# A change to a kernel

A Trainium2 kernel in raw Bass. Each change is traced through the code before it is run; then its result is given, and at the end why.

## The inputs

From the reference program:

~~~python
kernel_name = 'mk_adj_resnorm_d4_adj_r2_1a0648'
~~~

The reference program's inputs, by name, type and shape:

~~~text
x: float32 [3327, 64]
adj: float32 [3327, 3327]
L0_gnn_weights: float32 [4, 64, 64]
L0_gnn_bias: float32 [64]
L1_gnn_t: float32 [1]
L1_gnn_B: float32 [64, 64]
L1_gnn_W1: float32 [65, 128]
L1_gnn_b1: float32 [128]
L1_gnn_W2: float32 [128, 64]
L1_gnn_b2: float32 [64]
L2_gnn_weight: float32 [64, 64]
L2_gnn_bias: float32 [64]
L3_gnn_weight: float32 [64, 64]
L3_gnn_bias: float32 [64]
~~~

## The kernel

This version passes the check below. Parts that the changes do not touch are left out, as marked.

~~~python
import itertools
import struct
from contextlib import ExitStack
import concourse.bass as bass
from concourse import mybir
F32 = mybir.dt.float32
BF16 = mybir.dt.bfloat16
U16 = mybir.dt.uint16
I32 = mybir.dt.int32
U8 = mybir.dt.uint8
ALU = mybir.AluOpType
ACT = mybir.ActivationFunctionType
AX_X = mybir.AxisListType.X
P = 128
N = 3327
D = 64
NB = (N + P - 1) // P
NP = NB * P
HB = NB // 2
EPS = 1e-5
CHUNKS = [(10, 3), (3, 4), (7, 3), (0, 3)]
NC = len(CHUNKS)
PAIRS = NB // 2
CUM = [sum(n for _, n in CHUNKS[:c + 1]) for c in range(NC)]
# ... lines 25 to 30 left out
assert sum(c for _, c in CHUNKS) == HB and NB % 2 == 0
# ... lines 32 to 38 left out
CODES = NB + 1
FIRST_CODES = 14
LATE_STAGES, STAGES = 3, 6
WEIGHT_RING = 6
JOB_ORDER = [6, 7, 0, 1, 2, 3, 4, 5]
PAIRS_IN = {8: 5, 9: 7, 10: 7, 11: 7, 12: 6, 13: 8, 14: 6, 15: 5, 16: 5, 17: 7, 18: 5, 19: 5, 20: 5, 21: 7, 22: 6, 23: 5, 24: 4, 25: 2, 26: 2}
# ... lines 45 to 47 left out
QUARTER = HB * P // 4
HALF_BANKS = [(0, 2, 4, 5), (1, 3, 6, 7)]
NEAR = 0.5
ROOT = 1.39459825
# ... lines 52 to 58 left out
COLS = {}
# ... lines 60 to 66 left out
SLOT = NB * P
# ... lines 68 to 71 left out
ON_VECTOR = (2, 5, 8, 11)
NF = D + 3
KA, KB = 2 * D, D + 16
# ... lines 75 to 84 stand in the diff
BODY = FULL6 * STEP6
XW_GROUPS = [(0, 7), (7, 7), (14, 6), (20, 6)]
def pair_starts(cnt):
    return [0, cnt - 2]
def bf16_parts(v):
    parts = []
    for _ in range(3):
# ... lines 92 to 96 left out
ROOT_PARTS = bf16_parts(struct.unpack("<f", struct.pack("<f", ROOT))[0])
def gnn_kernel(nc, a_blocks, xt, x_nat, wx, early, consts, few, late, tri, out):
    with ExitStack() as ctx:
        def sb(name, shape, dt=F32):
            return ctx.enter_context(nc.sbuf_tensor(name, shape, dt))
        def sem(name):
            return ctx.enter_context(nc.semaphore(name))
        slots = sb("slots", [P, HB * SLOT])
        REGION = NB * D
        work = sb("work", [P, 5 * REGION])
        cst = sb("cst", [P, NCONST])
        few_sb = sb("few_sb", [P, 3])
        tri_sb = sb("tri_sb", [P, 2, P], BF16)
        wide_base = sb("wide_base", [P, 4 * P], U8)
        late_base = sb("late_base", [P, 3 * P], U8)
        codes = nc.dram_tensor("codes", (JOBS, P, CODES * 4 * P), U8, kind="Internal").ap()
        stats = sb("stats", [P, HB, 6])
        small = sb("small", [P, 8, NB])
        cols = sb("cols", [P, 12])
        neg_rs = sb("neg_rs", [P, NB])
        flag_i = sb("flag_i", [1, 1], I32)
        banks = ctx.enter_context(nc.psum_tensor("banks", [P, 8, 512], F32))
        hbias = cols[:, 9:10]
        base_bias = cols[:, 2:3]
        def const(name, rows=P):
            a, b = COLS[name]
            return cst[0:rows, a:b]
        ident = const("ident")
# ... lines 125 to 129 left out
        def words(a, n):
            return work[:, a:a + n]
# ... lines 132 to 135 left out
        def rows(n, h, s0, cnt):
# ... lines 137 to 139 left out
        X0, T1, X2 = -1, 1, 3
# ... lines 141 to 143 left out
        at = 3 * REGION + 3 * D
# ... lines 145 to 151 left out
        own, late_codes = 3 * REGION, REGION + 896
        spl_at = {11: own, 7: own + 192, 4: 768, 0: 1056, 24: own + 576, 17: own + 864, 20: own + 1152, 13: late_codes}
        assert 9 * D == 576 and SPL_W == 96 and 1152 + 4 * SPL_W <= REGION and 1056 + 4 * SPL_W <= REGION
        def split_of(j, cnt=1):
            first = max(b for b in spl_at if b <= j)
            return words(spl_at[first] + (j - first) * SPL_W, cnt * SPL_W).bitcast(BF16).rearrange("p (j c) -> p j c", c=3 * D)
        def steps_between(m):
            done = [range(k * HB + s0, k * HB + s0 + cnt) for k in range(2) for s0, cnt in CHUNKS][:m + 1]
# ... lines 160 to 166 left out
        stage = [words(own + 576 + 256 * n, 256).bitcast(U8) for n in range(LATE_STAGES)] + \
# ... lines 168 to 171 left out
        def stage_of(pair):
            return pair % STAGES if pair < LATE_PAIRS else (pair - LATE_PAIRS) % LATE_STAGES
        def stored_from(n, pairs):
            return 16 * sum(stage_of(pair) == n for pair in range(pairs))
        assert 896 + 768 <= REGION
        def base_of(job):
            c = job % NC
            if job < NC:
# ... lines 180 to 193 stand in the diff
        nf = words(0, NB * D).rearrange("p (b c) -> p b c", c=D)
        at = NB * (D + 1)
        v3 = words(at, REGION).rearrange("p (b c) -> p b c", c=D)
        at += REGION
        ot = words(at, 512)
        agg = words(at + 512, 4 * D).rearrange("p (b c) -> p b c", c=D)
        agg_flat = words(at + 512, 4 * D)
        tmp6 = words(at + 768, 4 * D).rearrange("p (b c) -> p b c", c=D)
        aggt = words(at + 1024, 2 * P)
        parts = words(at + 1280, NB * 6).bitcast(BF16).rearrange("p (b c) -> p b c", c=12)
        assert 1280 + NB * 6 <= 1440 and at + 1952 <= (X2 + 1) * REGION
        x3 = blocks(X2)
        stats6 = words(at + 1440, NB * 6).rearrange("p (b c) -> p b c", c=6)
        SQUARES_AT = at + 1952
        at = (X2 + 1) * REGION - NLATE
        assert SQUARES_AT + FINALS[0][1] * D <= at
        late_sb, lw3, lb3 = words(at, NLATE), words(at, 2 * D), words(at + 2 * D, D)
        t8 = SLOTS6 * SLOT
        ua, ub, va, vb = (slots[0:k, t8 + n * SLOT // 2:t8 + (n + 1) * SLOT // 2].bitcast(BF16)
                          for n, k in enumerate((KA, KB, KA, KB)))
# ... lines 214 to 222 stand in the diff
        sq = [pair_at(t8 + 4 * SLOT + 1024 * n) for n in range(2)]
        assert 1024 * S_PAIRS <= 2 * SLOT
        gen = [slots[:, t8 + 512 * n:t8 + 512 * (n + 1)] for n in range(12)]
        gen_s = gen[11]
        ut, vt, vt2 = (slots[0:NF, t8 + (2 + n) * SLOT:t8 + (3 + n) * SLOT] for n in range(3))
        gu = words(NB * (D + 1), NB * NF).rearrange("p (b c) -> p b c", c=NF)
# ... lines 229 to 232 left out
        l_ld = sem("late_weights_loaded")
# ... lines 234 to 243 left out
        prod = sem("chunk_product_done")
        y_rdy = sem("product_in_sbuf")
        bk = sem("product_turned_back")
        freed = sem("chunk_read")
        link = sem("vector_chain")
        ln_c = sem("norm_chain")
        ve = sem("variance_ready")
        rt = sem("root_ready")
        t4, c4, h4, a4, y4 = (sem(f"comm_{n}") for n in ("turned", "turned_in_sbuf", "hidden", "tanh", "read"))
# ... lines 253 to 263 left out
        el = [sem(f"codes_loaded_{part}") for part in ("early", "late")]
        fa = sem("decoded_by_act")
        fv = sem("decoded_by_vector")
        w_used = sem("weights_used")
        c5 = sem("decay_sum_in_sbuf")
        o5 = sem("decay_out")
        y5 = sem("decay_out_read")
        pm_t = sem("deviation_ready")
        pm_r = sem("deviation_turned")
        fl_i = sem("flag_ready")
# ... lines 274 to 280 stand in the diff
        mul_v = sem("times_a_vector")
        mul_p = sem("times_a_pool")
        s_used = sem("s_pairs_used")
        g_done = sem("general_forms_done")
        t_rdy = sem("general_weights_before_a")
# ... lines 286 to 300 left out
        def pairs_of(n):
            first = sum(count for at, count in PAIRS_IN.items() if at < n)
            return list(range(first, first + PAIRS_IN.get(n, 0)))
        def ring_free(eng, u):
            v = u - WEIGHT_RING
            if v < 0:
                if u == WEIGHT_RING - 1:
                    eng.wait_ge(prod, 7 * NC + 3)
# ... lines 309 to 312 left out
        def _(sp):
# ... lines 314 to 332 left out
            for c in range(NC):
                sp.wait_ge(prod, 2 * NC + c + 1)
# ... lines 335 to 341 left out
            for c in range(NC):
                sp.wait_ge(prod, 4 * NC + c + 1)
# ... lines 344 to 350 left out
            for c in range(NC):
                sp.wait_ge(prod, 6 * NC + c + 1)
# ... lines 353 to 355 left out
            def load_codes(half, e):
                first, n = e * FIRST_CODES, code_n[e]
                for c in range(NC):
                    w = CHUNKS[c][1] * P
                    src = codes[NC * (1 - half) + c][:, first * w:(first + n) * w]
                    if c == WIDE:
                        sp.dma_start(code_wide[e], src.rearrange("p (t w) -> p t w", w=w)).then_inc(el[e], 16)
                    else:
                        sp.dma_start(code_narrow[e][:, NARROW.index(c), :, :], src.rearrange("p (t w) -> p t w", w=w)).then_inc(el[e], 16)
            sp.wait_ge(prod, 7 * NC + 1)
            for n in range(STAGES):
# ... lines 367 to 377 stand in the diff
                sp.wait_ge(fa, CODES if e else FIRST_CODES)
                sp.wait_ge(fv, 2 * (CODES if e else FIRST_CODES))
                load_codes(1, e)
                if e == 0:
                    load_rows(3, 0)
            sp.wait_ge(y5, 4)
            sp.dma_start(late_sb, late).then_inc(l_ld, 16)
            wide = slots[:, 0:SLOTS6 * SLOT].rearrange("p (t w) -> p t w", t=2)
            with sp.Fori(2, FULL6) as t:
                sp.wait_ge(a_used, t - 1)
                src = a_blocks[0:FULL6 * STEP6].rearrange("(t b) q p w -> t p (b q) w", b=STEP6)
                sp.dma_start(wide[:, t % 2].rearrange("p (b w) -> p b w", b=STEP6 * RUNS), src[t]).then_inc(ld6, 16)
# ... lines 390 to 392 left out
            first = 0 if FULL6 % 2 == 0 else STEP6
# ... lines 394 to 413 left out
        def over_chunks(eng, body):
            body(0, 0, STEP6, True, STEP6)
            with eng.Fori(0, FULL6 // 2 - 1) as pair:
                body(pair * 2 + 1, 1, STEP6, False, STEP6)
# ... lines 418 to 425 stand in the diff
        def step6(q):
            t, h = divmod(q, PAIRS)
            return t, h, STEP6 if t < FULL6 else REST6
        def form_pair(q, w):
            b = 2 + 2 * (q % FORM_PAIRS)
            return banks[:, b:b + 2, 0:w]
# ... lines 432 to 437 left out
        def _(pool):
            with pool.Fori(0, 5) as g:
                for s in SLOT_ORDER:
                    pool.wait_ge(ld[s], 16 * g + 16)
                    pool.sem_inc(arrived, 1)
# ... lines 443 to 448 stand in the diff
                for q in range(TOTAL6):
                    t, h, cnt = step6(q)
# ... lines 451 to 465 left out
        def _(pe):
            pe.wait_ge(x_ld, 32)
            pe.wait_ge(w_r, 1)
            for n, (b0, cnt) in enumerate(XW_GROUPS):
                for b in range(b0, b0 + cnt):
                    last = pe.matmul(banks[:, 4 + n, (b - b0) * D:(b - b0 + 1) * D], xt_sb[:, b * P:(b + 1) * P], w0,
                                     start=True, stop=True)
                last.then_inc(xw_ps, 1)
            def product(n, c, chunk, all_arrived, operand, order, ready, between):
                s0, cnt = chunk
                pe.wait_ge(arrived, all_arrived)
                pe.wait_ge(y_rdy, n + 1)
                for h in range(PAIRS):
                    if h in between:
                        between[h]()
                    for side in range(2):
# ... lines 482 to 484 left out
                        last = pe.matmul(banks[side * D:(side + 1) * D, c % 2, 0:cnt * P], operand[:, order[at], :],
                                         a_slot[:, s0:s0 + cnt, order[at], :], start=(h == 0), stop=(h == PAIRS - 1))
                last.then_inc(prod, 1)
            def back(n, c, turn):
# ... lines 489 to 491 left out
                for i in range(CHUNKS[c][1]):
                    last = pe.matmul(banks[:, 2 + c % 2, i * w:(i + 1) * w], yt[c % 2][:, i * P:(i + 1) * P],
# ... lines 494 to 559 left out
            def sum4(m, c):
# ... lines 561 to 563 left out
                for i in range(CHUNKS[c][1]):
                    o = banks[:, 6 + c % 2, i * (D + 1):(i + 1) * (D + 1)]
                    pe.matmul(o, yt[c % 2][:, i * P:(i + 1) * P], const("btp"), start=True, stop=False)
                    last = pe.matmul(o[:, 0:D], ht[:, i * P:(i + 1) * P], const("w2"), start=False, stop=True)
# ... lines 568 to 579 left out
            def neighbours(half, t):
                if not half and t in splits_at:
                    pe.wait_ge(spl_rdy, splits_at[t])
                if t == 0:
                    pe.wait_ge(y_rdy, 8 * NC + 1 + half)
                    pe.wait_ge(y4, 2 * NC + 1 + half)
                    pe.wait_ge(c4, 2 * NC + 1)
                    pe.wait_ge(a4, 2 * NC + 1)
                u = half * CODES + t
                pe.wait_ge(fa, u + 1)
                pe.wait_ge(fv, 2 * u + 2)
# ... lines 591 to 593 left out
            def low_parts(half, steps):
                for n, bank in enumerate(HALF_BANKS[half]):
                    for t in steps:
                        side = t % 2
                        last = pe.matmul(banks[side * D:(side + 1) * D, bank, 0:QUARTER], split_of(NB - t)[:, 0, 2 * D:3 * D],
                                         wt[(half * CODES + t) % WEIGHT_RING][:, n * QUARTER:(n + 1) * QUARTER],
                                         start=False, stop=(t >= CODES - 2))
                last.then_inc(w_used, 1)
            def out5(half):
                pe.wait_ge(c5, 4 * (half + 1))
                for n, (b0, cnt) in enumerate(OUT5):
                    for b in range(b0, b0 + cnt):
# ... lines 606 to 612 stand in the diff
                    for step in steps:
                        neighbours(half, step)
# ... lines 615 to 623 stand in the diff
            pe.wait_ge(fl_i, 1)
            fast = pe.value_load(flag_i[0:1, 0:1], min_val=0, max_val=1)
            def aggregate(bank, cnt, jb, s):
                side = jb % 2
                return pe.matmul(banks[side * D:(side + 1) * D, bank, 0:cnt * P], nf[:, jb, :], s[:, 0:cnt * P],
                                 start=(jb < 2), stop=(jb >= NB - 2))
            def back6(t, cnt, bank):
                pe.wait_ge(e6, t + 3)
                for i in range(cnt):
                    at = i * (D + 1)
                    last = pe.matmul(banks[:, bank, at:at + D + 1], ot[:, i * P:(i + 1) * P], const("unfold"),
                                     start=True, stop=True)
                last.then_inc(b6, 1)
            def turn6(t, cnt, bank):
                pe.wait_ge(z6, t + 1)
                for i in range(cnt // 2):
                    last = pe.transpose(banks[:, bank, i * P:(i + 1) * P], agg_flat[:, i * P:(i + 1) * P], ident)
                last.then_inc(t6, 1)
            def out6(t, cnt, bank):
                pe.wait_ge(c6, t + 1)
                for i in range(cnt // 2):
                    last = pe.matmul(banks[:, bank, i * P:(i + 1) * P], aggt[:, i * P:(i + 1) * P], lw3,
                                     start=True, stop=True)
                last.then_inc(o6, 1)
# ... lines 648 to 651 left out
            def forms(q):
                t, h, cnt = step6(q)
                w = cnt * P
                before = q - FORM_PAIRS
                if before >= 0:
                    if before % PAIRS in ON_VECTOR:
                        pe.wait_ge(mul_v, times_by_vector(before + 1))
                    else:
                        pe.wait_ge(s_rdy, before + 1)
                for u in range(2):
                    jb, o = 2 * h + u, form_pair(q, w)[:, u]
                    pe.matmul(o, ua[:, jb * P:(jb + 1) * P], chunk_of(va, t, w), start=True, stop=False)
                    last = pe.matmul(o, ub[:, jb * P:(jb + 1) * P], chunk_of(vb, t, w), start=False, stop=True)
                last.then_inc(f_done, 1)
            def near(q):
# ... lines 667 to 680 left out
                else:
                    pe.wait_ge(mul_p, times_by_pool(q + 1))
                for u in range(2):
# ... lines 684 to 700 stand in the diff
                for stage in (back6, turn6, out6):
                    stage(FULL6, REST6, FULL6 % 2)
            with pe.Else():
                turned = 0
                for rnd in range(3):
                    pe.wait_ge(nat, rnd + 1)
                    for b0 in range(0, NB, 4):
                        pe.wait_ge(ft_c, turned + 1)
                        for b in range(b0, min(b0 + 4, NB)):
                            last = pe.transpose(banks[0:NF, 4 + turned % RING, (b - b0) * P:(b - b0 + 1) * P],
                                                gu[:, b, :], ident)
                        last.then_inc(ft_t, 1)
                        turned += 1
                pe.wait_ge(ft_c, RING + turned)
                def general(t, par, cnt, first, nxt):
                    for jb in range(NB):
                        pe.wait_ge(t_rdy, t * NB + (jb + RING))
                        for b, v in ((4, vt), (5, vt2)):
                            ins = pe.matmul(banks[:, b, 0:cnt * P], ut[:, jb * P:(jb + 1) * P], chunk_of(v, t, cnt * P),
                                            start=True, stop=True)
                        ins.then_inc(g_done, 1)
# ... lines 722 to 728 left out
                        pe.wait_ge(t_rdy, t * NB + (jb + RING + 1))
# ... lines 730 to 736 left out
        def _(act):
# ... lines 738 to 745 left out
            def root(nb, b0=0):
                act.activation(small[:, 3, b0:b0 + nb], small[:, 2, b0:b0 + nb], ACT.Sqrt).then_inc(rt, 1)
# ... lines 748 to 750 left out
            def store_codes(n, part):
                for pair in pairs_of(n)[part]:
# ... lines 753 to 755 left out
                    act.wait_ge(v_rdy, 2 * pair + 2)
                    to = stage_of(pair)
                    if stored_from(to, pair):
                        act.wait_ge(st_done[to], stored_from(to, pair))
                    act.activation(stage[to][:, 0:2 * w], counts[pair % 3][:, 0:2 * w], ACT.Relu,
                                   bias=cols[:, 3:4], scale=-1.0).then_inc(cv, 1)
                    act.wait_ge(cv, pair + 1)
                    act.dma_start(codes[job][:, (2 * i + 1) * w:(2 * i + 3) * w], stage[to][:, 0:2 * w])\
                        .then_inc(st_done[to], 16)
            for n in range(6 * NC):
                c = n % NC
                if n > 4 * NC:
                    act.wait_ge(ve, n - 4 * NC)
# ... lines 769 to 774 left out
            def turned4(m, c):
                act.wait_ge(t4, m + 1)
                act.copy(xt2, banks[:, 4, 0:2 * P].rearrange("p (q i) -> p q i", i=P)).then_inc(c4, 1)
            def tanh4(m, c):
                w = CHUNKS[c][1] * P
                act.wait_ge(h4, m + 1)
                act.activation(ht[:, 0:w], banks[:, 5, 0:w], ACT.Tanh, bias=hbias).then_inc(a4, 1)
            def decode(u):
                half, t = divmod(u, CODES)
                e, at = divmod(t, FIRST_CODES)
                act.wait_ge(el[e], 64 * (half + 1))
                ring_free(act, u)
                to = wt[u % WEIGHT_RING].bitcast(U16)
                act.activation(to[:, 0:6 * P].rearrange("p (c w) -> p c w", c=2), code_narrow[e][:, 0:2, at, :], ACT.Relu,
                               bias=cols[:, 11:12] if t else base_bias, scale=128.0 if t else -128.0).then_inc(fa, 1)
# ... lines 790 to 796 stand in the diff
                c, n = m % NC, m + 6 * NC
                act.wait_ge(ve, 2 * NC + m)
                root(CHUNKS[(m - 1) % NC][1])
# ... lines 800 to 805 left out
                store_codes(n, slice(None))
            for u in range(3, 2 * CODES):
                half, t = divmod(u, CODES)
                decode(u)
                if u == 5:
                    act.wait_ge(ve, 4 * NC)
# ... lines 812 to 823 stand in the diff
                act.wait_ge(b6, t + 1)
                act.copy(ot[:, 0:cnt * P], banks[:, bank, 0:cnt * P]).then_inc(e6, 1)
            def turned6(t, cnt, bank):
                act.wait_ge(t6, t + 1)
                act.copy(aggt[:, 0:cnt // 2 * P], banks[:, bank, 0:cnt // 2 * P]).then_inc(c6, 1)
            def final_acts(nth):
                b0, nb, transformed = FINALS[nth]
                cols_ = slice(b0, b0 + nb)
                act.wait_ge(y6, transformed)
                act.square(words(SQUARES_AT, nb * D), words(NB * (D + 1) + b0 * D, nb * D)).then_inc(th, 1)
                yield
                act.wait_ge(vr, 2 * nth + 1)
                act.activation(small[:, 1, cols_], small[:, 0, cols_], ACT.Sqrt).then_inc(th, 1)
                yield
                act.wait_ge(vr, 2 * nth + 2)
                act.activation(small[:, 5, cols_], small[:, 4, cols_], ACT.Tanh).then_inc(th, 1)
            def final_root(nth, b0, nb):
                act.wait_ge(ve, 4 * NC + (3 + nth))
# ... lines 842 to 851 left out
            def squares(q):
                t, h, cnt = step6(q)
                w = cnt * P
                act.wait_ge(f_done, q + 1)
                if q >= 2:
                    act.wait_ge(s_rdy, q - 1)
                act.activation(sq[q % 2][:, :, 0:w], form_pair(q, w), ACT.Square, bias=cols[:, 10:11]).then_inc(q_done, 1)
                if t and h == AHEAD6:
                    act.wait_ge(s_used, t * PAIRS)
                    sums6(t - 1, STEP6, (t - 1) % 2)
# ... lines 862 to 873 stand in the diff
                act.wait_ge(s_used, TOTAL6)
                last_acts(FULL6 % 2)
            with act.Else():
                turned = 0
                for dst in (ut, vt, vt2):
                    for b0 in range(0, NB, 4):
                        w = min(4, NB - b0) * P
                        act.wait_ge(ft_t, turned + 1)
                        act.copy(dst[:, b0 * P:b0 * P + w], banks[0:NF, 4 + turned % RING, 0:w]).then_inc(ft_c, 1)
# ... lines 883 to 903 left out
                for _ in final_acts(0):
# ... lines 905 to 908 left out
        def _(dve):
            linked = [0]
            def chain(ins):
# ... lines 912 to 918 stand in the diff
            chain(dve.memset(base_bias, DECODE_BASE))
            chain(dve.memset(cols[:, 3:4], float(CUT)))
            chain(dve.memset(cols[:, 10:11], ROOT - MID))
            dve.wait_ge(x_ld, 32)
            chain(dve.tensor_tensor(w0, w0, wx_sb[:, 1, :], ALU.subtract))
# ... lines 924 to 950 left out
                def step(ins):
                    n[0] += 1
                    ins.then_inc(ln_c, 1)
                    dve.wait_ge(ln_c, base + n[0])
# ... lines 955 to 977 left out
            def stats_of(ap, s0, cnt):
                for s in range(s0, s0 + cnt):
                    last = dve.bn_stats(stats[:, s, :], ap[:, (s - s0) * D:(s - s0 + 1) * D])
                return last
# ... lines 982 to 1081 left out
            for m in range(2 * NC):
# ... lines 1083 to 1091 left out
                early = iter(range(2 * CODES)) if m == 2 * NC - 1 else iter(())
# ... lines 1093 to 1097 left out
                dve.wait_ge(bk, m + (6 * NC + 3))
# ... lines 1099 to 1102 left out
                dve.sem_inc(y4, 1)
# ... lines 1104 to 1110 left out
                first, steps = steps_between(m)
# ... lines 1112 to 1120 left out
                for u in itertools.islice(early, 2):
                    decode(u)
                chain(dve.tensor_copy(parts4[:, :, D:2 * D], d))
                dve.tensor_tensor(parts4[:, :, 2 * D:3 * D], d, parts4[:, :, D:2 * D], ALU.subtract).then_inc(spl_rdy, 1)
                count_codes(m + 6 * NC + 1, slice(None))
            def bias5(half):
                x2 = rows(X2, half, 0, HB)
                chain(dve.tensor_tensor(by_block(x2), by_block(x2), const("lb2").unsqueeze(1).to_broadcast([P, HB, D]), ALU.add))
# ... lines 1129 to 1152 stand in the diff
                chain(dve.tensor_scalar(mean, mean, 0.5, None, ALU.mult))
                chain(dve.tensor_tensor(dif, dif, dif, ALU.mult))
                chain(dve.scalar_tensor_tensor(nrm, dif, D / 4.0, nrm, ALU.mult, ALU.add))
                chain(dve.tensor_scalar(var, nrm, 0.25 / D, EPS / 4, ALU.mult, ALU.add))
                dve.sem_inc(ve, 1)
                yield
                chain(dve.tensor_tensor(x, x, mean.unsqueeze(2).to_broadcast([P, nb, D]), ALU.subtract))
                yield
                dve.wait_ge(rt, 4 * NC + 1 + nth)
                inverse_root(b0, b0 + nb, chain)
                chain(dve.tensor_tensor(nrm, nrm, rec, ALU.mult))
                chain(dve.tensor_tensor(nrm, nrm, rec, ALU.mult))
                yield
                chain(dve.tensor_tensor(x, x, rec.unsqueeze(2).to_broadcast([P, nb, D]), ALU.mult))
            for u in early:
                half, t = divmod(u, CODES)
                decode(u)
                if not half and t in (15, 18):
                    bias5(0 if t == 15 else 1)
# ... lines 1172 to 1187 stand in the diff
            chain(dve.scalar_tensor_tensor(dev, dev, -1.0, dev, ALU.mult, ALU.max))
            chain(dve.tensor_tensor(dev[:, NB - 1:NB], dev[:, NB - 1:NB], const("valid"), ALU.mult))
            dve.tensor_reduce(cols[:, 0:1], dev, AX_X, ALU.max).then_inc(pm_t, 1)
            dve.tensor_scalar(mm, bb, MIN_NORM, None, ALU.max)
            chain(dve.tensor_scalar(deg, neg_rs[:, :], -1.0, 1e-8, ALU.mult, ALU.max))
            dve.reciprocal(beta, bb)
            chain(dve.reciprocal(deg, deg))
            dve.wait_ge(l_ld, 16)
            dve.wait_ge(pm_r, 1)
            chain(dve.tensor_reduce(cols[0:1, 1:2], banks[0:1, 2, 0:P], AX_X, ALU.max))
            chain(dve.tensor_scalar(cols[0:1, 2:3], cols[0:1, 1:2], NEAR, None, ALU.is_le))
# ... lines 1199 to 1206 stand in the diff
                if isinstance(t, int):
                    return ap[:, t * STEP6 * width:(t * STEP6 + cnt) * width]
                return ap[:, 0:FULL6 * STEP6 * width].rearrange("p (t w) -> p t w", t=FULL6)[:, t, :]
            GATHER = 7
            def gather6(t, cnt, bank):
                n = [0]
                def step(ins):
                    n[0] += 1
                    ins.then_inc(gl, 1)
                    dve.wait_ge(gl, t * GATHER + n[0])
                x = by_block(some(t, cnt, region(X2), D))
                o = banks[:, bank, 0:cnt * (D + 1)].rearrange("p (b c) -> p b c", c=D + 1)
                sums, last = o[:, :, 0:D], o[:, :, D]
# ... lines 1220 to 1234 left out
            def read6(t, cnt, bank):
                dve.wait_ge(o6, t + 1)
                dve.tensor_tensor(by_block(some(t, cnt, words(NB * (D + 1), REGION), D)), by_block(banks[:, bank, 0:cnt * D]),
                                  lb3.unsqueeze(1).to_broadcast([P, cnt, D]), ALU.add).then_inc(y6, 1)
# ... lines 1239 to 1243 left out
            def final_parts(nth):
                b0, nb, transformed = FINALS[nth]
                ss, root, rec, vn, tanh = (small[:, i, b0:b0 + nb] for i in (0, 1, 2, 4, 5))
# ... lines 1247 to 1309 left out
            def near(q, early, gather):
# ... lines 1311 to 1327 left out
                if t and h == 12:
                    read6(t - 1, STEP6, (t - 1) % 2)
                if t == FULL6 - 1:
# ... lines 1331 to 1362 stand in the diff
                for q in range(TOTAL6):
                    t, h, _ = step6(q)
                    if h == 0:
                        gather = gather6(t - 1, STEP6, (t - 1) % 2)
                    near(q, early, gather)
                assert next(early, None) is None
# ... lines 1369 to 1371 left out
            with dve.Else():
# ... lines 1373 to 1375 left out
                dve.tensor_copy(gu[:, :, D], nrm).then_inc(nat, 1)
                dve.wait_ge(ft_c, RING + NT)
# ... lines 1378 to 1380 left out
                dve.tensor_copy(gu[:, :, D + 1], nrm).then_inc(nat, 1)
                dve.wait_ge(ft_c, RING + 2 * NT)
                chain(dve.memset(gu[:, :, D + 1:D + 2], 1.0))
                dve.tensor_copy(gu[:, :, D], nrm).then_inc(nat, 1)
# ... lines 1385 to 1388 left out
                def general(t, par, cnt, first, nxt):
                    w = cnt * P
                    with dve.Fori(0, NB) as jb:
                        it = t * NB + jb
                        n = [0]
                        def step(ins):
                            n[0] += 1
                            ins.then_inc(gc, 1)
                            dve.wait_ge(gc, it * KG + n[0])
                        dm, rec, r, root, z, lp, lm, f, qq, mask, tmp = (g[:, 0:w] for g in gen[0:11])
# ... lines 1399 to 1466 left out
        first = COLS[name][0] + col
        consts[row:row + a.shape[0], first:first + a.shape[1]] = a
    eye = np.eye(D, dtype=f32)
    early = np.tile(np.concatenate([eye, w[1], eye, w[2], w[3], np.repeat(g["L1_gnn_B"].T[D - 1:], D, 0)], 1), (2, 1))
# ... lines 1471 to 1473 left out
    for half in (0, D):
        late[half:half + D, half:half + D] = g["L3_gnn_weight"]
    for half in (0, D):
# ... lines 1477 to 1499 left out
~~~

## The check

Each version is built for the chip and then run in the instruction-level simulator with its race detector on. The run must end, and the outputs must be finite and agree with the reference within bounds. A version can fail by a data race, a semaphore race, a deadlock, NaN or inf, wrong values, a read of memory that it has not written, or a refusal by the build. The simulator fills memory that was never written with NaN and refuses most reads of bytes that still belong to an earlier tile.

## Change 1, to the kernel above

~~~diff
--- before.py
+++ after.py
@@ -75,10 +75,16 @@
 HALF_NAT = KB + D
 RING = 4
 TOTAL6 = (FULL6 + 1) * PAIRS
+EARLY = 12
+EARLY_TURNS = [(0, 8), (8, 4)]
+LATE_TURNS = [(12, 8), (20, 6)]
+LATE_RING = 3
 FORM_PAIRS = 3
 S_PAIRS = 6
 AHEAD6 = 4
 LN_STEPS = 11
+PART_PAIRS = ((0, 0), (0, 1), (1, 0), (1, 1), (0, 2), (2, 0))
+EARLY_STEPS = 5 + 1 + 8 + 2 + 12 + 2 + 4
 NORMS5 = [(0, HB), (HB, HB)]
 OUT5 = [(0, 7), (7, 6)]
 FINALS = [(0, (FULL6 - 2) * STEP6, FULL6 - 2), ((FULL6 - 2) * STEP6, 2 * STEP6, FULL6), (FULL6 * STEP6, REST6, FULL6 + 1)]
@@ -180,14 +186,14 @@
                 return wide_base[:, :] if c == WIDE else words(own + (0, 96, 1408)[NARROW.index(c)], 96).bitcast(U8)
             return (late_base[:, :], counts[1][:, 0:4 * P], counts[2][:, 0:3 * P], late_base[:, :])[c]
         assert 2 * 96 <= 3 * D and 1408 + 96 <= REGION
-        code_at = [10 * SLOT, 8 * SLOT]
+        code_at = [8 * SLOT, 10 * SLOT]
         code_n = [FIRST_CODES, CODES - FIRST_CODES]
         code_narrow, code_wide = [], []
         for e in range(2):
             w = 3 * code_n[e] * 96
             code_narrow.append(slots[:, code_at[e]:code_at[e] + w].bitcast(U8).rearrange("p (c t w) -> p c t w", c=3, w=3 * P))
             code_wide.append(slots[:, code_at[e] + w:code_at[e] + w + code_n[e] * P].bitcast(U8).rearrange("p (t w) -> p t w", w=4 * P))
-        ring_at = [10 * SLOT + FIRST_CODES * QUARTER + 2 * QUARTER * n for n in range(5)] + [8 * SLOT + (CODES - FIRST_CODES) * QUARTER]
+        ring_at = [10 * SLOT + (CODES - FIRST_CODES) * QUARTER + 2 * QUARTER * n for n in range(5)] + [8 * SLOT + FIRST_CODES * QUARTER]
         assert ring_at[4] + 2 * QUARTER <= HB * SLOT and ring_at[5] + 2 * QUARTER <= 10 * SLOT
         wt = [slots[:, at:at + 2 * QUARTER].bitcast(BF16) for at in ring_at]
         oh = region(T1)
@@ -214,9 +220,21 @@
         nat_w = NB * HALF_NAT
         natural_f = slots[:, t8 + 2 * SLOT:t8 + 2 * SLOT + nat_w].bitcast(BF16).rearrange("p (b u c) -> p b u c", u=2, c=HALF_NAT)
         nu, nv = natural_f[:, :, 0, :], natural_f[:, :, 1, :]
-        tiles5 = ((va, nu, 0, KA, -2.0), (ua, nv, 0, KA, 1.0), (ub, nu, D, KB, 1.0), (vb, nv, D, KB, -2.0))
-        turns5 = [[(b0, tile) for b0 in range(0, NB, 8) for tile in pair] for pair in (tiles5[:2], tiles5[2:])]
+        early_w = EARLY * HALF_NAT // 2
+        early_nu, early_nv = (ap.bitcast(BF16).rearrange("p (b c) -> p b c", c=HALF_NAT)
+                              for ap in (words(REGION, early_w), slots[:, t8 + EARLY * P // 2:t8 + EARLY * P // 2 + early_w]))
+        early_parts = words(own + 1536, EARLY * 6).bitcast(BF16).rearrange("p (b c) -> p b c", c=12)
+        early_r, early_nb = words(own + 1536 + EARLY * 6, EARLY), words(own + 1536 + EARLY * 7, EARLY)
+        assert early_w <= 896 and EARLY * P // 2 + early_w <= SLOT // 2 and 1536 + EARLY * 8 <= REGION
+        def tiles_of(u, v):
+            return ((va, u, 0, KA, -2.0), (ua, v, 0, KA, 1.0), (ub, u, D, KB, 1.0), (vb, v, D, KB, -2.0))
+        early_turns = [(b0, cnt, tile) for tile in tiles_of(early_nu, early_nv) for b0, cnt in EARLY_TURNS]
+        late_turns = [(b0, cnt, tile) for pair in (0, 2) for b0, cnt in LATE_TURNS for tile in tiles_of(nu, nv)[pair:pair + 2]]
         assert nat_w <= 2 * SLOT
+        def early_bank(n, rows):
+            return banks[0:rows, (0, 2, 4, 5)[n % 4], :].bitcast(BF16)
+        def late_bank(n, rows):
+            return banks[0:rows, (6, 7, 1)[n % LATE_RING], :].bitcast(BF16)
         def pair_at(at):
             return slots[:, at:at + 1024].rearrange("p (u w) -> p u w", u=2)
         st = [pair_at(t8 + 2 * SLOT + 1024 * n) for n in range(S_PAIRS)]
@@ -274,7 +292,11 @@
         nat = sem("features_ready")
         ft_t = sem("features_turned")
         ft_c = sem("features_copied")
-        ft_v = sem("features_copied_vector")
+        e_r = sem("early_norms_ready")
+        pf = sem("early_features_chain")
+        fe_t = sem("early_features_turned")
+        fe_c = sem("early_features_copied")
+        nl = sem("late_features_ready")
         f_done = sem("form_pairs_done")
         q_done = sem("square_pairs_done")
         s_rdy = sem("weight_pairs_before_a")
@@ -367,11 +389,10 @@
                 sp.wait_ge(st_done[n], stored_from(n, JOBS * PAIRS))
             for n in range(JOBS):
                 sp.wait_ge(b8_st[n], 16)
+            load_codes(0, 1)
+            sp.wait_ge(prod, 7 * NC + 3)
             load_codes(0, 0)
-            sp.wait_ge(prod, 7 * NC + 2)
             load_rows(1, 0)
-            sp.wait_ge(prod, 7 * NC + 3)
-            load_codes(0, 1)
             sp.dma_start(a_runs[:, SLOTS6 - 1], a_rows[SLOTS6 - 1]).then_inc(ld[SLOTS6 - 1], 16)
             sp.wait_ge(prod, 8 * NC)
             for e in range(2):
@@ -418,8 +439,6 @@
                 body(pair * 2 + 2, 0, STEP6, False, STEP6)
             body(FULL6 - 1, 1, STEP6, False, REST6)
             body(FULL6, 0, REST6, False, 0)
-        def turned5(stage, n, rows):
-            return banks[0:rows, 2 * stage + n % 2, :].bitcast(BF16)
         def rows_in(t):
             first = 5 * HB + SLOTS6
             return first if isinstance(t, int) and t == 0 else t + (first - 1)
@@ -443,6 +462,39 @@
             for s in (3, 4, 5, 6, 7, 0, 1, 2):
                 pool.wait_ge(ld[s], 16 * 6)
                 pool.sem_inc(arrived, 1)
+            done = [0]
+            def step(ins):
+                done[0] += 1
+                ins.then_inc(pf, 1)
+                pool.wait_ge(pf, done[0])
+            pool.wait_ge(bk, 8 * NC + 2)
+            pool.wait_ge(fa, CODES + FIRST_CODES)
+            pool.wait_ge(fv, 2 * (CODES + FIRST_CODES))
+            pool.wait_ge(e_r, 1)
+            first, norms, beta = nf[:, 0:EARLY, :], small[:, 0, 0:EARLY], small[:, 5, 0:EARLY]
+            step(pool.tensor_tensor(first, x3[:, 0:EARLY, :], beta.unsqueeze(2).to_broadcast([P, EARLY, D]), ALU.mult))
+            step(pool.tensor_copy(early_nu[:, :, 0:D], first))
+            step(pool.tensor_copy(early_nv[:, :, 0:D], early_nu[:, :, 0:D]))
+            step(pool.tensor_copy(early_nu[:, :, D:2 * D], early_nu[:, :, 0:D]))
+            step(pool.tensor_tensor(early_nv[:, :, D:2 * D], first, early_nu[:, :, 0:D], ALU.subtract))
+            assert done[0] == 5
+            step(pool.tensor_tensor(early_nb, norms, beta, ALU.mult))
+            for at, values in ((0, early_nb), (3, beta)):
+                step(pool.tensor_copy(early_parts[:, :, at], values))
+                step(pool.tensor_tensor(early_r, values, early_parts[:, :, at], ALU.subtract))
+                step(pool.tensor_copy(early_parts[:, :, at + 1], early_r))
+                step(pool.tensor_tensor(early_parts[:, :, at + 2], early_r, early_parts[:, :, at + 1], ALU.subtract))
+            step(pool.tensor_scalar(early_parts[:, :, 6:9], early_parts[:, :, 3:6], -0.5, None, ALU.mult))
+            step(pool.tensor_scalar(early_parts[:, :, 9:12], early_parts[:, :, 0:3], -0.5, None, ALU.mult))
+            for i, (a, b) in enumerate(PART_PAIRS):
+                step(pool.tensor_copy(early_nu[:, :, KA + i:KA + i + 7:6], early_parts[:, :, a:a + 4:3]))
+                step(pool.tensor_copy(early_nv[:, :, KA + i:KA + i + 7:6], early_parts[:, :, 6 + b:6 + b + 4:3]))
+            step(pool.memset(early_nu[:, :, KA + 12:KA + 15], 1.0))
+            step(pool.memset(early_nu[:, :, KA + 15:KA + 16], 0.0))
+            for i, part in enumerate(ROOT_PARTS):
+                step(pool.memset(early_nv[:, :, KA + 12 + i:KA + 13 + i], part / 2))
+            step(pool.memset(early_nv[:, :, KA + 15:KA + 16], 0.0))
+            assert done[0] == EARLY_STEPS
             pool.wait_ge(fl_i, 1)
             fast = pool.value_load(flag_i[0:1, 0:1], min_val=0, max_val=1)
             with pool.If(fast != 0):
@@ -606,7 +658,7 @@
                         at = BY_COLUMN.index(b) * P
                         last = pe.matmul(banks[:, HALF_BANKS[half][n], (b - b0) * D:(b - b0 + 1) * D], oh[:, at:at + P], const("lw2"),
                                          start=True, stop=True)
-                last.then_inc(o5, 1)
+                    last.then_inc(o5, 1)
             for half in range(2):
                 for t in range(0, NB, 2):
                     steps = range(t, t + 2 if t + 2 < NB else CODES)
@@ -615,9 +667,15 @@
                     low_parts(half, steps)
                     if half == 0 and t == 0:
                         sum4(2 * NC - 1, NC - 1)
-                    if half == 1 and t == 4:
+                    if half == 1 and t == 2:
                         out5(0)
             out5(1)
+            for n, (b0, cnt, (_, src, off, k, _)) in enumerate(early_turns):
+                pe.wait_ge(pf, 5 if n < 2 * len(EARLY_TURNS) else EARLY_STEPS)
+                pe.wait_ge(fe_c, n - 3) if n >= 4 else pe.wait_ge(y5, 2)
+                for b in range(b0, b0 + cnt):
+                    last = pe.transpose(early_bank(n, k)[:, (b - b0) * P:(b - b0 + 1) * P], src[:, b, off:off + k], tri_sb[:, 1, :])
+                last.then_inc(fe_t, 1)
             pe.wait_ge(l_ld, 16)
             pe.wait_ge(pm_t, 1)
             pe.transpose(banks[0:1, 2, 0:P], cols[:, 0:1], ident).then_inc(pm_r, 1)
@@ -684,17 +742,18 @@
                     last = aggregate(t % 2, cnt, 2 * h + u, st[q % S_PAIRS][:, u])
                 last.then_inc(s_used, 1)
             with pe.If(fast != 0):
-                for stage, copied in enumerate((ft_c, ft_v)):
-                    pe.wait_ge(nat, stage + 1)
-                    for n, (b0, (_, src, off, k, _)) in enumerate(turns5[stage]):
-                        pe.wait_ge(copied, n + RING - 1)
-                        for b in range(b0, min(b0 + 8, NB)):
-                            last = pe.transpose(turned5(stage, n, k)[:, (b - b0) * P:(b - b0 + 1) * P],
-                                                src[:, b, off:off + k], tri_sb[:, 1, :])
-                        last.then_inc(ft_t, 1)
-                pe.wait_ge(ft_c, RING + len(turns5[0]))
-                pe.wait_ge(ft_v, RING + len(turns5[1]))
-                for q in range(AHEAD6):
+                pe.wait_ge(fe_c, len(early_turns))
+                for q in range(2):
+                    forms(q)
+                for n, (b0, cnt, (_, src, off, k, _)) in enumerate(late_turns):
+                    pe.wait_ge(nl, 1) if n < 4 else pe.wait_ge(nat, 1)
+                    if n >= LATE_RING:
+                        pe.wait_ge(ft_c, RING + n - LATE_RING + 1)
+                    for b in range(b0, b0 + cnt):
+                        last = pe.transpose(late_bank(n, k)[:, (b - b0) * P:(b - b0 + 1) * P], src[:, b, off:off + k], tri_sb[:, 1, :])
+                    last.then_inc(ft_t, 1)
+                pe.wait_ge(ft_c, RING + len(late_turns))
+                for q in range(2, AHEAD6):
                     forms(q)
                 for q in range(TOTAL6):
                     near(q)
@@ -790,7 +849,7 @@
             def sums5(half):
                 act.wait_ge(w_used, PAIRS * (half + 1))
                 if half:
-                    act.wait_ge(o5, half)
+                    act.wait_ge(o5, 2 * half)
                 for n in range(2):
                     act.copy(oh[:, n * QUARTER:(n + 1) * QUARTER], banks[:, HALF_BANKS[half][n], 0:QUARTER]).then_inc(c5, 1)
             for m in range(2 * NC):
@@ -812,12 +871,17 @@
                     root(CHUNKS[-1][1])
                 if half and t == 3:
                     sums5(0)
-                if half and t == 16:
+                if half and t == 11:
                     act.wait_ge(ve, 4 * NC + 1)
                     root(NORMS5[0][1], NORMS5[0][0])
             sums5(1)
-            act.wait_ge(ve, 4 * NC + 2)
-            root(NORMS5[1][1], NORMS5[1][0])
+            act.wait_ge(fv, 2 * (CODES + FIRST_CODES))
+            for n, (b0, cnt, (to, _, _, k, factor)) in enumerate(early_turns):
+                act.wait_ge(fe_t, n + 1)
+                act.mul(to[:, b0 * P:(b0 + cnt) * P], early_bank(n, k)[:, 0:cnt * P], factor).then_inc(fe_c, 1)
+                if n == 4:
+                    act.wait_ge(ve, 4 * NC + 2)
+                    root(NORMS5[1][1], NORMS5[1][0])
             act.wait_ge(fl_i, 1)
             fast = act.value_load(flag_i[0:1, 0:1], min_val=0, max_val=1)
             def sums6(t, cnt, bank):
@@ -862,12 +926,13 @@
                 if t and h == 12:
                     turned6(t - 1, STEP6, (t - 1) % 2)
             with act.If(fast != 0):
-                for n, (b0, (dst, _, _, k, factor)) in enumerate(turns5[0]):
-                    w = min(8, NB - b0) * P
+                early = final_acts(0)
+                for q in range(2):
+                    squares(q)
+                for n, (b0, cnt, (to, _, _, k, factor)) in enumerate(late_turns):
                     act.wait_ge(ft_t, n + 1)
-                    act.mul(dst[:, b0 * P:b0 * P + w], turned5(0, n, k)[:, 0:w], factor).then_inc(ft_c, 1)
-                early = final_acts(0)
-                for q in range(TOTAL6):
+                    act.mul(to[:, b0 * P:(b0 + cnt) * P], late_bank(n, k)[:, 0:cnt * P], factor).then_inc(ft_c, 1)
+                for q in range(2, TOTAL6):
                     squares(q)
                     if q // PAIRS == FULL6 - 1 and q % PAIRS in (0, 2, 4):
                         next(early, None)
@@ -912,7 +977,7 @@
                 linked[0] += 1
                 ins.then_inc(link, 1)
                 dve.wait_ge(link, linked[0])
-            for s, n in ((y_rdy, 2), (bk, 2), (freed, 2), (c4, 1), (a4, 1), (y4, 2), (ft_c, RING), (ft_v, RING), (t_rdy, RING),
+            for s, n in ((y_rdy, 2), (bk, 2), (freed, 2), (c4, 1), (a4, 1), (y4, 2), (ft_c, RING), (t_rdy, RING),
                          (e6, 2), (b6, 1)):
                 dve.sem_inc(s, n)
             chain(dve.memset(cols[:, 11:12], DECODE))
@@ -1129,24 +1194,24 @@
             def sums5(half):
                 dve.wait_ge(w_used, PAIRS * (half + 1))
                 if half:
-                    dve.wait_ge(o5, half)
+                    dve.wait_ge(o5, 2 * half)
                 for n in range(2, 4):
                     dve.tensor_copy(oh[:, n * QUARTER:(n + 1) * QUARTER], banks[:, HALF_BANKS[half][n], 0:QUARTER]).then_inc(c5, 1)
             def read5(half):
-                dve.wait_ge(o5, half + 1)
                 for n, (b0, cnt) in enumerate(OUT5):
+                    dve.wait_ge(o5, 2 * half + n + 1)
                     o = rows(X2, half, b0, cnt)
                     dve.tensor_tensor(o, banks[:, HALF_BANKS[half][n], 0:cnt * D], o, ALU.add).then_inc(y5, 1)
+                    dve.wait_ge(y5, 2 * half + n + 1)
+                    last = stats_of(o, b0, cnt)
+                chain(last)
             nrm = small[:, 0, :]
-            def norm5(nth, read):
+            def norm5(nth):
                 b0, nb = NORMS5[nth]
-                x, flat = x3[:, b0:b0 + nb, :], words((X2 + 1) * REGION + b0 * D, nb * D)
+                x = x3[:, b0:b0 + nb, :]
                 dif, var, std, rec, mean, nrm = (small[:, i, b0:b0 + nb] for i in (1, 2, 3, 4, 7, 0))
                 def col(i):
                     return stats[:, 0:nb, i]
-                dve.wait_ge(y5, read)
-                chain(stats_of(flat, 0, nb))
-                yield
                 dve.tensor_tensor(mean, col(1), col(4), ALU.add)
                 dve.tensor_tensor(dif, col(1), col(4), ALU.subtract)
                 chain(dve.tensor_tensor(nrm, col(2), col(5), ALU.add))
@@ -1172,16 +1237,19 @@
                 if half:
                     if t == 3:
                         sums5(0)
-                    if t == 8:
+                    if t == 6:
                         read5(0)
-                    if t == 10:
-                        norming = norm5(0, 2)
-                    if t in (10, 12, 14, 17, 19):
+                        norming = norm5(0)
+                    if t in (7, 9, 12, 14):
                         next(norming, None)
+                    if t == 15:
+                        chain(dve.tensor_scalar(small[:, 1, 0:EARLY], small[:, 0, 0:EARLY], -1.0, 1.0, ALU.mult, ALU.add))
+                        dve.reciprocal(small[:, 5, 0:EARLY], small[:, 1, 0:EARLY]).then_inc(e_r, 1)
             sums5(1)
             read5(1)
-            for _ in norm5(1, 4):
+            for _ in norm5(1):
                 pass
+            dve.wait_ge(pf, EARLY_STEPS)
             nrm, bb, dev, mm, deg, beta, g1, bg1 = (small[:, i, :] for i in range(8))
             dve.tensor_scalar(bb, nrm, -1.0, 1.0, ALU.mult, ALU.add)
             chain(dve.tensor_scalar(dev, nrm, -float(D), None, ALU.add))
@@ -1199,8 +1267,15 @@
             dve.tensor_copy(flag_i[:, :], cols[0:1, 2:3]).then_inc(fl_i, 1)
             dve.tensor_tensor(g1, mm, deg, ALU.mult)
             nb_ = dev
-            dve.tensor_tensor(nf, x3, beta.unsqueeze(2).to_broadcast([P, NB, D]), ALU.mult)
-            chain(dve.tensor_tensor(nb_, nrm, beta, ALU.mult))
+            later = slice(EARLY, NB)
+            dve.tensor_tensor(nb_, nrm, beta, ALU.mult)
+            chain(dve.tensor_tensor(nf[:, later, :], x3[:, later, :], beta[:, later].unsqueeze(2).to_broadcast([P, NB - EARLY, D]),
+                                    ALU.mult))
+            chain(dve.tensor_copy(nu[:, later, 0:D], nf[:, later, :]))
+            dve.tensor_copy(nv[:, later, 0:D], nu[:, later, 0:D])
+            dve.tensor_copy(nu[:, later, D:2 * D], nu[:, later, 0:D])
+            dve.tensor_tensor(nv[:, later, D:2 * D], nf[:, later, :], nu[:, later, 0:D], ALU.subtract).then_inc(nl, 1)
+            dve.wait_ge(nl, 1)
             dve.wait_ge(fl_i, 1)
             fast = dve.value_load(flag_i[0:1, 0:1], min_val=0, max_val=1)
             def some(t, cnt, ap, width):
@@ -1331,32 +1406,24 @@
                     next(early, None)
             with dve.If(fast != 0):
                 saved = linked[0]
-                chain(dve.tensor_copy(nu[:, :, 0:D], nf))
-                dve.tensor_copy(nv[:, :, 0:D], nu[:, :, 0:D])
-                dve.tensor_copy(nu[:, :, D:2 * D], nu[:, :, 0:D])
-                dve.tensor_tensor(nv[:, :, D:2 * D], nf, nu[:, :, 0:D], ALU.subtract).then_inc(nat, 1)
-                dve.wait_ge(nat, 1)
                 chain(dve.tensor_tensor(nf[:, :, D - 1], nb_, beta, ALU.add))
-                r = tmp6.rearrange("p b c -> p (b c)")[:, 0:NB]
-                for at_, src in ((0, nb_), (3, beta)):
-                    chain(dve.tensor_copy(parts[:, :, at_], src))
-                    chain(dve.tensor_tensor(r, src, parts[:, :, at_], ALU.subtract))
-                    chain(dve.tensor_copy(parts[:, :, at_ + 1], r))
-                    chain(dve.tensor_tensor(parts[:, :, at_ + 2], r, parts[:, :, at_ + 1], ALU.subtract))
-                dve.tensor_scalar(parts[:, :, 6:9], parts[:, :, 3:6], -0.5, None, ALU.mult)
-                chain(dve.tensor_scalar(parts[:, :, 9:12], parts[:, :, 0:3], -0.5, None, ALU.mult))
-                for i, (a, b) in enumerate(((0, 0), (0, 1), (1, 0), (1, 1), (0, 2), (2, 0))):
-                    dve.tensor_copy(nu[:, :, KA + i:KA + i + 7:6], parts[:, :, a:a + 4:3])
-                    dve.tensor_copy(nv[:, :, KA + i:KA + i + 7:6], parts[:, :, 6 + b:6 + b + 4:3])
-                dve.memset(nu[:, :, KA + 12:KA + 15], 1.0)
-                dve.memset(nu[:, :, KA + 15:KA + 16], 0.0)
+                parts_, nu_, nv_ = parts[:, later], nu[:, later], nv[:, later]
+                r = tmp6.rearrange("p b c -> p (b c)")[:, 0:NB - EARLY]
+                for at_, src in ((0, nb_[:, later]), (3, beta[:, later])):
+                    chain(dve.tensor_copy(parts_[:, :, at_], src))
+                    chain(dve.tensor_tensor(r, src, parts_[:, :, at_], ALU.subtract))
+                    chain(dve.tensor_copy(parts_[:, :, at_ + 1], r))
+                    chain(dve.tensor_tensor(parts_[:, :, at_ + 2], r, parts_[:, :, at_ + 1], ALU.subtract))
+                dve.tensor_scalar(parts_[:, :, 6:9], parts_[:, :, 3:6], -0.5, None, ALU.mult)
+                chain(dve.tensor_scalar(parts_[:, :, 9:12], parts_[:, :, 0:3], -0.5, None, ALU.mult))
+                for i, (a, b) in enumerate(PART_PAIRS):
+                    dve.tensor_copy(nu_[:, :, KA + i:KA + i + 7:6], parts_[:, :, a:a + 4:3])
+                    dve.tensor_copy(nv_[:, :, KA + i:KA + i + 7:6], parts_[:, :, 6 + b:6 + b + 4:3])
+                dve.memset(nu_[:, :, KA + 12:KA + 15], 1.0)
+                dve.memset(nu_[:, :, KA + 15:KA + 16], 0.0)
                 for i, part in enumerate(ROOT_PARTS):
-                    dve.memset(nv[:, :, KA + 12 + i:KA + 13 + i], part / 2)
-                dve.memset(nv[:, :, KA + 15:KA + 16], 0.0).then_inc(nat, 1)
-                for n, (b0, (dst, _, _, k, factor)) in enumerate(turns5[1]):
-                    w = min(8, NB - b0) * P
-                    dve.wait_ge(ft_t, len(turns5[0]) + n + 1)
-                    dve.tensor_scalar(dst[:, b0 * P:b0 * P + w], turned5(1, n, k)[:, 0:w], factor, None, ALU.mult).then_inc(ft_v, 1)
+                    dve.memset(nv_[:, :, KA + 12 + i:KA + 13 + i], part / 2)
+                dve.memset(nv_[:, :, KA + 15:KA + 16], 0.0).then_inc(nat, 1)
                 chain(dve.scalar_tensor_tensor(g1, g1, C3, beta, ALU.mult, ALU.mult))
                 chain(dve.tensor_tensor(bg1, bb, g1, ALU.mult))
                 early = final_parts(0)
~~~

### Trace

1. Hunks in order.
- Constants: EARLY=12, turn lists, LATE_RING=3, EARLY_STEPS=34.
- `code_at` swapped, `ring_at` recomputed.
- `early_nu`, `early_nv`, `early_parts`, new turn lists, `early_bank` (0,2,4,5), `late_bank` (6,7,1).
- `ft_v` dropped; `e_r`, `pf`, `fe_t`, `fe_c`, `nl` added.
- SP: code loads reordered.
- Pool: 34 chained steps building early features.
- PE: `o5` per bank, `out5(0)` at t==2, early turns before the flag, forms 0 and 1 before late turns.
- ACT: `o5` waits, root at t==11, early turns with a root after n==4, late turns after squares 0 and 1.
- DVE: `read5` with statistics, `norm5` shortened, `e_r`, wait on `pf`, late features with `nl` and `nat`.

2. Code layout. N=3327 gives NB=26, HB=13, SLOT=3328, QUARTER=416. Part 0 takes 14*416=5824 words at 26624..32448; part 1 takes 5408 at 33280..38688. Ring 0..4 runs 38688..42848, below 43264. Ring 5 is 32448..33280. All disjoint, and the two asserts hold.

3. Do the loads land on live A slots? `CHUNKS` frees slots 10-12 at `prod` 7*NC+1, slots 3-6 at +2, slots 7-9 at +3. `load_codes(0, 1)` goes to slots 10-11 after +1. `load_codes(0, 0)` goes to slots 8-9 behind `sp.wait_ge(prod, 7 * NC + 3)`. Ring 5 lies in slot 9, and `ring_free` waits for the same count. Closed.

4. `o5` counts. With `last.then_inc(o5, 1)` inside the loop over two `OUT5` entries, each half gives 2. Half 1 sums wait `2 * half`=2, so `oh` has been read. `read5` waits 1, 2, then 3, 4. PE reaches `out5(0)` after steps 2 and 3 of half 1; ACT and DVE run `sums5(0)` straight after decoding t=3, needing `w_used` 13, already reached. No cycle.

5. `norm5` trips. Three yields make four segments, taken at t=7, 9, 12, 14. `ve` rises at t=7, ACT takes the root at t=11, DVE waits for `rt` at t=12. At t=15 the chained subtract precedes the reciprocal that raises `e_r`. `y5` is waited before each `stats_of`. The chained last statistic precedes the first reader. Closed.

6. Pool count: 5, +1, +2*4=8, +2, +6*2=12, +2, +3+1=4, total 34 = EARLY_STEPS. The operands are all SBUF, which GpSimd may use. Every step waits on `pf`, so a core reading another core's partitions is covered as well. `early_nu` is words 1664..2528, below `late_codes` at 2560. Taking `SLOTS6` as 8, as the slot list in Pool suggests, `early_nv` is 27392..28256 inside `ua`, past its columns 0..1535 (words 26624..27392). The code bytes below are finished at `fa` 41 and `fv` 82, both waited. `early_parts` starts at own+1536, where the splits end. Closed.

7. Deadlock over the root? DVE `norm5(1)` waits for `rt`, which ACT raises after n==4. ACT n=4 needs `fe_t` 5; PE n=4 needs `pf` 34 and `fe_c` 1. Pool needs only things done at t=15 or earlier, plus PE's backs. DVE raises `ve` before it waits for `rt`. PE finishes `out5(1)` first. No cycle.

8. Early PSUM banks. `early_turns` has 4 tiles * 2 = 8 entries. n=0,4 use bank 0; n=1,5 bank 2; n=2,6 bank 4; n=3,7 bank 5. PE n=5 waits `fe_c` 2, so ACT has read n=1; n=7 waits `fe_c` 4. First use: banks 0 and 2 are freed by `pe.wait_ge(y5, 2)`, banks 4 and 5 by the `c5` wait in `out5`. Reuse inside the loop closes.

9. What follows the loop on PE? `pe.wait_ge(l_ld, 16)`, `pe.wait_ge(pm_t, 1)`, then `pe.transpose(banks[0:1, 2, 0:P], cols[:, 0:1], ident)`. This writes bank 2, partition 0, words 0..127. ACT n=5 reads `early_bank(5, 80)`: bank 2, partitions 0..79, bf16 columns 0..511, that is words 0..255. The bytes overlap. Is ACT n=5 ordered before the transpose?
- PE's own highest `fe_c` wait is 4, from n=7; n=5 finishing makes it 6.
- `pm_t` comes from DVE, which waited for `rt` from `root(NORMS5[1][1], NORMS5[1][0])`. ACT issues that root when `n == 4`, before n=5, so it proves `fe_c` 5 at most.
- `dve.wait_ge(pf, EARLY_STEPS)` orders Pool only. The printed DVE lines up to `pm_t` have no `fe_c` wait.
- `l_ld` follows `sp.wait_ge(y5, 4)`, from DVE; ACT n=5 is not in it.
- The wait `pe.wait_ge(fe_c, len(early_turns))` comes later, inside the If.
Nothing orders the read and the write. It is also a PSUM bank conflict: the Trainium skill's PSUM page says TensorE writing while ScalarE reads the same bank and quadrant is an error, to be guarded by semaphore per bank and quadrant. Usually ACT n=5 would finish during the DVE norm work, but that is time, not order.

10. Do the other banks conflict? Forms 0 and 1 use banks 2,3 and 4,5 after `fe_c` 8; bank 3 was read by `read5(1)`, before `pm_t`, and bank 2 by the reduction before `fl_i`. Late banks 6,7 were copied before `out5(1)`, and bank 1 was read before `pm_t`. Late reuse waits `ft_c`, seeded with RING=4: n=3 waits 5, one copy. Forms 2 waits for all 8 copies. Closed.

11. `st` against `nu`. Both start at 33280. `st[1]` is 34304..35328; block b=12 of `nu`/`nv` starts at 33280+12*144=35008. PE transposes n=4 and n=5 read it after `nat`. Previously `f_done` 1 implied that all turns were over; now forms 0 and 1, and ACT squares 0 and 1, precede them. A weight write to `st[1]` gated only by `q_done` 2 would be unordered with those reads. The body of DVE `near` is left out, so this stays a possible second race.

12. Early `nv` in `ua`: late `ua` turns start after `fe_c` 8, hence after every early transpose. Late `nu`/`nv` writes on DVE follow `read5(1)`, which implies all decodes were consumed. Closed.

13. Weighing. No count fails and no cycle appears; values would be right under likely timing. The bank 2 overlap between ACT's sixth early copy and PE's deviation transpose is missing an edge on every schedule, and all its waits are printed. The `st[1]` overlap points the same way. The forecast is a data race; the remaining chance is that the detector judges only accesses that come close in time.

Verdict before the run: it fails with a data race (chance of passing: 18 in 100).

### Result

The version failed with a data race.

~~~text
RaceCondition: Single-core race (core 0)
WRITE(work) without proper synchronization with prior op READ(work) which is Pool instruction #13, but this WRITE is only synchronized with Pool instructions through #4. The current op is SDMA packets on HWDGE queue of SP (qSPDynamicHW) engines 0,1,2,3,4,5,6,7,8,9,10,11,12,13,14,15 (#98 on engine 0).
Prior Instruction I-324 :  PL TensorTensor wait:S[early_features_chain]>=7 out=[dt.float32@work_set+6600:[[8320, 128], [1, 12]]] in=[dt.float32@work_set+6612:[[8320, 128], [1, 12]], dt.bfloat16@work_set+13056:[[16640, 128], [12, 12]]] op=AluOpType.subtract  update:S[early_features_chain]++1
Current Instruction I-208 :  SP DMACopy wait:S[decay_out_read]>=4 out=[dt.float32@work_set+6464:[[8320, 128], [1, 192]]] in=[dt.float32@late_set:[[192, 128], [1, 192]]] queue=qSPDynamicHW mode=Copy oob_is_err=True cce_op=AluOpType.bypass single_packet=False ant_dge_precooked=True  update:S[late_weights_loaded]+=16
~~~

## Trying a fix

The current operation is SP's load of `late_sb`, writing `work` words 6464..6656 behind `y5` 4. The prior one, Pool's eighth chained step, subtracts the first part from `early_nb`: it reads word 6612 and bf16 offset 13056 (word 6528), and writes `early_r` at 6600. With `own` = 4992, the new scratch spans 6528..6624, inside the load's target. `y5` counts DVE's reads and says nothing of Pool, so the change's placement of `early_parts` set this off. SP needs `pf` at `EARLY_STEPS`; waiting keeps the packed layout. Two missing edges of the same kind are mended too: step 9's bank 2, where PE is made to wait for all `fe_c`, and step 11's `st[1]`, likely written by DVE `near(1)` while late turns read block 12; DVE is made to wait for all `ft_t`.

~~~diff
--- before.py
+++ after.py
@@ -403,4 +403,5 @@
                     load_rows(3, 0)
             sp.wait_ge(y5, 4)
+            sp.wait_ge(pf, EARLY_STEPS)
             sp.dma_start(late_sb, late).then_inc(l_ld, 16)
             wide = slots[:, 0:SLOTS6 * SLOT].rearrange("p (t w) -> p t w", t=2)
@@ -679,4 +680,5 @@
             pe.wait_ge(l_ld, 16)
             pe.wait_ge(pm_t, 1)
+            pe.wait_ge(fe_c, len(early_turns))
             pe.transpose(banks[0:1, 2, 0:P], cols[:, 0:1], ident).then_inc(pm_r, 1)
             pe.wait_ge(fl_i, 1)
@@ -1425,4 +1427,5 @@
                     dve.memset(nv_[:, :, KA + 12 + i:KA + 13 + i], part / 2)
                 dve.memset(nv_[:, :, KA + 15:KA + 16], 0.0).then_inc(nat, 1)
+                dve.wait_ge(ft_t, len(late_turns))
                 chain(dve.scalar_tensor_tensor(g1, g1, C3, beta, ALU.mult, ALU.mult))
                 chain(dve.tensor_tensor(bg1, bb, g1, ALU.mult))
~~~

The load now follows Pool's last scratch access, bank 2 is read out before the deviation transpose, and `st[1]` waits for all eight late turns. No wait closes a cycle: Pool needs neither SP's load nor `l_ld`, ACT's eight early copies need only `ve`, and late turns need squares 0 and 1, not DVE weights. No storage moves. The remaining risk is another overlap in left-out lines that the first race hid. Chance of passing: 77 in 100.

The patched version passed the check.

The passing run confirms that the new waits close no cycle and leave the outputs right; the patched version was not run on a chip. The `pf` wait cures the reported race and gives up overlap of the load with Pool's chain; count 28 already covers the scratch. The other two waits were not tested alone, and the `ft_t` one rests on left-out lines of `near`. The forecast's "ACT's eight early copies need only `ve`" is false: they wait for `fe_t` and `fv` too.

## Why change 1 failed

The message shows the rule: a write must be ordered after every earlier read of the same bytes. Between a Pool instruction and a DMA issued from SP, that order needs a semaphore path. `dve.wait_ge(pf, EARLY_STEPS)` gives no such path, because it comes after DVE's last `read5` add and SP does not wait for it. Before the change Pool had no scratch under `late_sb`, so the `y5` wait was enough.

A chip has the same missing order: the DMA could corrupt the norm parts, or Pool could overwrite `lw3` and `lb3`. Not run.

The trace in hindsight. The forecast of a data race was right, but its cause was not the one reported: the trace rested on bank 2, while the message is about `work`. Step 6 is false: "`early_parts` starts at own+1536, where the splits end. Closed." The splits do end there, but `late_sb` lies over the same words. Step 9 names the `y5` wait behind `l_ld` without checking the load's destination.

The missing order of step 9 recounts correctly, though no message reports it: PE had waited for at most `fe_c` 4 and, through `pm_t`, 5, while the sixth copy reads bank 2. The patched version supplies it. Step 11's possible `st[1]` overlap rests on left-out lines. The patched version waits for `ft_t` there too, and neither run settles whether that wait was needed.

To carry over. When scratch for an added engine is carved from a shared buffer, list every name over those words, DMA destinations included, and check that what the DMA waits for, directly or through another engine, covers the new engine's accesses.
